# A change to a kernel

A Trainium2 kernel in raw Bass. Each change is traced through the code before it is run; then its result is given, and at the end why.

## The inputs

From the reference program:

~~~python
kernel_name = 'mk_prb_d1_jaxref_r4_65530d'
_drawn_inputs = setup_inputs
def setup_inputs(seed: int=0):
    np.random.seed(seed)
    _w = jnp.asarray
    def _L0_attn_setup():
        import jax, jax.numpy as jnp
        import numpy as np
        B, S, D_MODEL, N_HEADS = (2, 512, 512, 16)
        HEAD_DIM = D_MODEL // N_HEADS
        ROPE_BASE = 10000.0
        def _rope_cos_sin(seq_len, head_dim, dtype):
            inv_freq = 1.0 / ROPE_BASE ** (jnp.arange(0, head_dim, 2, dtype=jnp.float32) / head_dim)
            t = jnp.arange(seq_len, dtype=jnp.float32)
            freqs = jnp.outer(t, inv_freq)
            emb = jnp.concatenate([freqs, freqs], axis=-1)
            return (jnp.cos(emb).astype(dtype), jnp.sin(emb).astype(dtype))
        def _rotate_half(x):
            half = x.shape[-1] // 2
            return jnp.concatenate([-x[..., half:], x[..., :half]], axis=-1)
        def _apply_rope(q, k):
            cos, sin = _rope_cos_sin(q.shape[2], q.shape[3], q.dtype)
            cos = cos[None, None]
            sin = sin[None, None]
            q = q * cos + _rotate_half(q) * sin
            k = k * cos + _rotate_half(k) * sin
            return (q, k)
        key = jax.random.key(seed)
        kx, kq, kk, kv, ko = jax.random.split(key, 5)
        s = 1.0 / np.sqrt(D_MODEL)
        return {'x': jax.random.normal(kx, (B, S, D_MODEL), dtype=jnp.float32), 'Wq': jax.random.normal(kq, (D_MODEL, D_MODEL), dtype=jnp.float32) * s, 'Wk': jax.random.normal(kk, (D_MODEL, D_MODEL), dtype=jnp.float32) * s, 'Wv': jax.random.normal(kv, (D_MODEL, D_MODEL), dtype=jnp.float32) * s, 'Wo': jax.random.normal(ko, (D_MODEL, D_MODEL), dtype=jnp.float32) * s}
    _L0_attn_in = _L0_attn_setup()
    def _L0_ffn_setup():
        import jax, jax.numpy as jnp
        import numpy as np
        NUM_EXPERTS_PER_TOK = 2
        key = jax.random.key(seed)
        k1, k2, k3, k4 = jax.random.split(key, 4)
        B, S, D, O, E = (4, 512, 512, 512, 8)
        x = jax.random.normal(k1, (B, S, D), dtype=jnp.float32)
        gate_w = jax.random.normal(k2, (E, D), dtype=jnp.float32) * (1.0 / np.sqrt(D))
        expert_w = jax.random.normal(k3, (E, O, D), dtype=jnp.float32) * (1.0 / np.sqrt(D))
        expert_b = jax.random.normal(k4, (E, O), dtype=jnp.float32) * 0.01
        return {'x': x, 'gate_w': gate_w, 'expert_w': expert_w, 'expert_b': expert_b}
    _L0_ffn_in = _L0_ffn_setup()
    _d = {'L0_attn_x': _L0_attn_in['x'], 'L0_attn_Wq': _L0_attn_in['Wq'], 'L0_attn_Wk': _L0_attn_in['Wk'], 'L0_attn_Wv': _L0_attn_in['Wv'], 'L0_attn_Wo': _L0_attn_in['Wo'], 'L0_ffn_gate_w': _L0_ffn_in['gate_w'], 'L0_ffn_expert_w': _L0_ffn_in['expert_w'], 'L0_ffn_expert_b': _L0_ffn_in['expert_b']}
    _x0 = _d['L0_attn_x']
    _d['L0_attn_x'] = jax.random.normal(jax.random.fold_in(jax.random.key(seed), 1), (8, 512, 512), dtype=_x0.dtype)
    del _x0
    return _d
def setup_inputs(seed=0):
    import zlib
    import numpy as np
    out = dict(_drawn_inputs(seed))
    spreads = {}
    factors = {'L0_ffn_expert_b': 8.0}
    for name, (base, spread) in spreads.items():
        noise = np.random.default_rng([zlib.crc32(name.encode()), seed]).standard_normal(out[name].shape)
        drawn = base * np.exp(spread * noise) if base else spread * noise
        out[name] = jnp.asarray(drawn.astype(out[name].dtype))
    for name, factor in factors.items():
        out[name] = (out[name] * factor).astype(out[name].dtype)
    return out
~~~

## The kernel

This version passes the check below. Parts that the changes do not touch are left out, as marked.

~~~python
import numpy as np
import concourse.bass as bass
from concourse import mybir
F32 = mybir.dt.float32
F16 = mybir.dt.float16
BF16 = mybir.dt.bfloat16
I32 = mybir.dt.int32
ALU = mybir.AluOpType
ACT = mybir.ActivationFunctionType
AX = mybir.AxisListType
P = 128
EXP_ONE = 1 << 23
# ... lines 13 to 17 left out
class Steps:
    def __init__(self, engine, sem):
        self.engine, self.sem, self.n, self.before = engine, sem, 0, 0
    def link(self, ins, wait=None):
        self.n += 1
        ins.then_inc(self.sem, 1)
        (wait or type(self.engine).wait_ge)(self.engine, self.sem, self.before + self.n)
    def enter(self, per_turn):
        self.outside, self.per_turn = self.n, per_turn
    def turn(self, i):
        self.n, self.before = 0, self.outside + i * self.per_turn
    def leave(self, turns):
        assert self.n == self.per_turn, (self.n, self.per_turn)
        self.n, self.before = self.outside + turns * self.per_turn, 0
def moe_attention_layer(nc, x, w_all, gate, bias, trig, small, out):
    B, S, D = x.shape
    NM = w_all.shape[0]
    E = gate.shape[2]
    NQ = NM - E
    C = D // P
    J = S // P
    T = B * S
    NT = T // P
    NTILE = -(-(2 * NT + E - 1) // 4) * 4
    NCOL = E * NT + 8
    HG = 4
    G = D // P
    HD = P // HG
    N = B * G
    x_v = x.rearrange("b (j p) d -> b p j d", p=P)
    x_t = x.rearrange("b (j p) d -> (b j) p d", p=P)
# ... lines 49 to 54 stand in the diff
        size = int(np.prod(shape[1:])) * (2 if dtype in (F16, BF16) else 4)
        o = place[0] if offset is None else offset
        t = nc.alloc_sbuf_tensor_at(name, shape, dtype, offset=o)
        place[0] = o + (size + 31 & ~31)
        return t
    ident16 = at("ident16", [P, P], F16)
    before16 = at("before16", [P, P], F16)
    ones16 = at("ones16", [P, P], F16)
    ident32 = at("ident32", [P, P], F32)
# ... lines 64 to 76 left out
    factors = at("factors", [P, 3], F32)
# ... lines 78 to 111 left out
    w_att = at("w_att", [P, NQ, 2, C, D], F16)
# ... lines 113 to 130 left out
    past = at("past", [P, NTILE, E], F32)
    n_past = at("n_past", [P, NTILE], F32)
    t_past = at("t_past", [P, NTILE], F32)
# ... lines 134 to 140 stand in the diff
    place[0] = moe0 - 4 * E * D
    trig_sb = at("trig_sb", [P, 2, S], F32)
    plain = [at(f"plain_{n}", [P, S], F32) for n in "qk"]
    turned = [at(f"turned_{n}", [P, S], F32) for n in "qk"]
    qk_hl = [at(f"{n}_hl", [P, 2, S], F16) for n in "qk"]
    v_sb = [at(f"v_sb{u}", [P, J, P], F32) for u in range(2)]
    p_sb = [at(f"p_sb{u}", [P, 2, S], F32) for u in range(2)]
    o_sb = at("o_sb", [P, S], F32)
    sum_sb = [at(f"sum_sb{u}", [P, D], F32) for u in range(2)]
    y_in = [at(f"y_in{u}", [P, 2, D], F32) for u in range(2)]
    idx_y = [at(f"idx_y{u}", [P, 2], I32) for u in range(2)]
# ... lines 152 to 158 stand in the diff
        return psum[:, BANK_S + 2 * u:BANK_S + 2 * u + 2, :]
    def half(bank):
        return banks[bank].bitcast(F16)
    def sem(name):
        return nc.alloc_semaphore(name)
    const_in, gate_in, table_zero = sem("const_in"), sem("gate_in"), sem("table_zero")
    x_loaded = [sem("x_loaded0"), sem("x_loaded1")]
    w_loaded = [sem("w_loaded0"), sem("w_loaded1")]
    xn_stored = [sem("xn_stored0"), sem("xn_stored1")]
    dve_own, pool_own = sem("dve_own"), sem("pool_own")
    consts_made = sem("consts_made")
    amax_done, amax_everywhere, scale_done = sem("amax_done"), sem("amax_everywhere"), sem("scale_done")
    w_hi_done, w_lo_done = sem("w_hi_done"), sem("w_lo_done")
    var_done, std_done, xn_done, x_hi_done, x_lo_done = (sem(n) for n in ("var_done", "std_done", "xn_done", "x_hi_done", "x_lo_done"))
    xt_done, xT_copied, gate_done, logit_read = (sem(n) for n in ("xt_done", "xT_copied", "gate_done", "logit_read"))
    chosen_done, rank_done, rank_read, target_done = (sem(n) for n in ("chosen_done", "rank_done", "rank_read", "target_done"))
    scattered = [sem("scattered0"), sem("scattered1")]
    gap_done, gap_exp, w12_done, tiles_done, table_loaded, bias_loaded = (sem(n) for n in ("gap_done", "gap_exp", "w12_done", "tiles_done", "table_loaded", "bias_loaded"))
    slots_final = sem("slots_final")
    gathered = [sem(f"gathered{u}") for u in range(4)]
    xg_turned, xgT_copied, y_done, y_scaled = (sem(n) for n in ("xg_turned", "xgT_copied", "y_done", "y_scaled"))
    y_stored = [sem(f"y_stored{u}") for u in range(4)]
    waited_apart = sem("waited_apart")
    trig_in, qk_summed, qk_rotated, qk_roped, qk_hi, qk_lo = (sem(n) for n in ("trig_in", "qk_summed", "qk_rotated", "qk_roped", "qk_hi", "qk_lo"))
    q_stacked = [sem(f"q_stacked{u}") for u in range(2)]
    k_stacked = [sem(f"k_stacked{u}") for u in range(2)]
    v_summed, v_read, factors_done = sem("v_summed"), sem("v_read"), sem("factors_done")
    scores_done, shift_done, exp_done, pt_turned = (sem(n) for n in ("scores_done", "shift_done", "exp_done", "pt_turned"))
    pt_copied = [sem(f"pt_copied{u}") for u in range(2)]
# ... lines 188 to 193 stand in the diff
    def scale_ops(dve, own, m, at=None):
        own.link(dve.tensor_scalar(expo[:, m].bitcast(F32), amax_all[:, m if at is None else at], 2.0 ** -60, None, ALU.max))
        own.link(dve.tensor_scalar(expo[:, m], expo[:, m], 0x7F800000, None, ALU.bitwise_and))
        own.link(dve.tensor_scalar(up[:, m], expo[:, m], -1.0, float((254 + LOG_W) * EXP_ONE), ALU.mult, ALU.add))
        return dve.tensor_scalar(down[:, m], expo[:, m], float(-(LOG_W + LOG_X) * EXP_ONE), None, ALU.add)
# ... lines 199 to 202 left out
    BANK_S, BANK_PT, BANK_MISC = 0, 4, 6
    BANK_Q, BANK_O = BANK_MISC, BANK_MISC + 1
    UNITS = 2 * J
    PT_FILLS = 13
    FILL_R = 2
# ... lines 208 to 228 left out
    with block:
        @block.sync
        def _(sp):
# ... lines 232 to 255 left out
            sp.wait_ge(w_lo_done, E + 1)
            sp.wait_ge(xt_done, NT)
            sp.wait_ge(target_done, B)
            for u in range(2):
                sp.wait_ge(xn_stored[u], 16 * (B // 2))
            sp.dma_start(bias_all[:], bias.unsqueeze(0).broadcast_to([P, E, D])).then_inc(bias_loaded, 16)
            for m in range(NQ):
                if m >= 2:
                    sp.wait_ge(w_lo_done, E + m)
                sp.dma_start(wq_in[m % 2][:], w_all[E + m]).then_inc(w_loaded[m % 2], 16)
            for u in range(2):
                sp.wait_ge(scattered[u], 16 * J * B)
            sp.dma_start(tok_of[:], slot_table.rearrange("(p c) o -> p (c o)", p=P)).then_inc(table_loaded, 16)
            sp.wait_ge(tiles_done, 1)
            def store_y(s, u):
                sp.wait_ge(y_scaled, s + 1)
                sp.dma_start(y_rows[bass.ds(s * P, P), :], y_sb[u][:]).then_inc(y_stored[u], 16)
            with sp.Fori(0, NTILE // 4) as i:
                for u in range(4):
                    store_y(4 * i + u, u)
            for u in range(4):
                sp.wait_ge(y_stored[u], 16 * (NTILE // 4))
# ... lines 278 to 330 stand in the diff
        def _(pool):
            own = Steps(pool, pool_own)
            own.link(pool.memset(zero_i[:], 0))
            own.link(pool.memset(ident16[:], 0.0))
            own.link(pool.memset(ident32[:], 0.0))
# ... lines 336 to 385 left out
            def gather(s, u, turn, first=False):
                col = pool.value_load(exp_col[0:1, 1, bass.ds(s, 1)], min_val=0, max_val=NCOL - 1)
                if not first:
                    pool.wait_ge(gathered[u], 16 * turn)
                    pool.wait_ge(xg_turned, s - 3)
                own.link(pool.tensor_copy(idx[u][:], tok_of[:, bass.ds(col, 1)]), wait_apart)
# ... lines 392 to 400 left out
            own.leave(NTILE // 4 - 1)
            def rope(what, n):
                w = 2 * n + what
                pool.wait_ge(qk_rotated, w + 1)
                own.link(pool.tensor_tensor(turned[what][:], turned[what][:], trig_sb[:, 1, :], ALU.mult))
                pool.tensor_tensor(plain[what][:], plain[what][:], turned[what][:], ALU.add).then_inc(qk_roped, 1)
# ... lines 407 to 436 stand in the diff
                pool.wait_ge(y_stored[u], 16 * (NTILE // 4))
            for what in range(2):
# ... lines 439 to 458 stand in the diff
            act.activation(gate_hl[:, :, 0:E], gate_f[:], ACT.Identity, scale=up[:, GM:GM + 1].bitcast(F32)).then_inc(w_hi_done, 1)
            def batch(b, u, half_b, first=False):
                act.wait_ge(var_done, b + 1)
                act.activation(std[:], var_eps[:], ACT.Sqrt).then_inc(std_done, 1)
                act.wait_ge(xn_done, b + 1)
                if not first:
                    act.wait_ge(xn_stored[u], 16 * half_b)
                    act.wait_ge(xt_done, J * (b - 1))
                act.activation(x_hl[u][:, :, 0, :], x_n[:], ACT.Copy).then_inc(x_hi_done, 1)
                act.wait_ge(scale_done, b + 2)
                act.activation(w_exp[:, bass.ds(b, 1), 0, :, :].rearrange("p m c d -> p (m c) d"), w_in[u][:], ACT.Identity,
                               scale=up[:, bass.ds(b, 1)].bitcast(F32)).then_inc(w_hi_done, 1)
                for j in range(J):
                    act.wait_ge(xt_done, J * b + j + 1)
                    act.activation(xT[:, :, bass.ds(b * S + j * P, P)],
                                   half(BANK_XT + j).rearrange("p (c t) -> p c t", t=P), ACT.Copy).then_inc(xT_copied, 1)
# ... lines 475 to 486 left out
            def copy_xgT(s, u, first=False):
# ... lines 488 to 490 left out
                act.activation(x_gT[u][:], half(u).rearrange("p (c t) -> p c t", t=P), ACT.Copy).then_inc(xgT_copied, 1)
# ... lines 492 to 494 left out
            with act.Fori(1, NTILE // 2) as i:
                for u in range(2):
                    copy_xgT(2 * i + u, u)
# ... lines 498 to 506 stand in the diff
                    act.wait_ge(pv_done, n - 1)
                act.activation(v_sb[g % 2][:], banks[BANK_O][:].rearrange("p (j d) -> p j d", j=J), ACT.Copy,
                               scale=2.0 ** -LOG_V).then_inc(v_read, 1)
            def exps(b, g, k, free=True):
                n, i, pair = G * b + g, k // 2, k % 2
                W = (i + 1) * P
                act.wait_ge(shift_done, UNITS * n + k + 1)
# ... lines 514 to 516 left out
                for h in range(2):
                    last = act.activation(p_sb[k % 2][:, h, 0:W], banks[BANK_S + 2 * (k % 2) + h][:, 0:W], ACT.Exp,
                                          bias=shift[:, k % 2, h:h + 1], scale=factors[:, 0:1],
                                          accum_out=den[g % 2][:, i, 2 * pair + h:2 * pair + h + 1])
                last.then_inc(exp_done, 1)
            def copy_pt(b, g, k, a):
                n = G * b + g
                bank = pt_bank(g, a)
# ... lines 525 to 531 stand in the diff
                    copy_pt(b, g, 7, 1)
                exps(b, g, 1, prev)
                if prev:
                    bank = pt_bank(g, FILL_R)
                    act.wait_ge(pt_turned, fill(n, FILL_R) + 1)
                    if not (isinstance(n, int) and n == 1):
                        act.wait_ge(o_lo, n - 1)
                    act.activation(o_sb[:], banks[BANK_PT + bank][:], ACT.Copy).then_inc(pt_copied[bank], 1)
# ... lines 540 to 551 stand in the diff
                    act.wait_ge(pv_done, n)
# ... lines 553 to 559 stand in the diff
                copy_pt(b, g, 5, 10)
                exps(b, g, 7)
                copy_pt(b, g, 6, 12)
                if nxt:
                    take_v(n + 1, g + 1, prev)
            act.wait_ge(y_scaled, NTILE)
            for what in range(2):
                high_qk(what, 0)
# ... lines 568 to 586 stand in the diff
            def ranks(b, v, first=False):
                bank = banks[BANK_RANK + v]
                pe.wait_ge(chosen_done, b + 1)
                if not first:
                    pe.wait_ge(rank_read, b - 1)
                for j in range(J + 1):
                    o = bank[:, j * E:(j + 1) * E]
                    for k in range(j + (j < J)):
                        now = pe.matmul(o, before16[:] if k == j else ones16[:], chosen[:, k * E:(k + 1) * E],
                                        start=k == 0, stop=k == min(j, J - 1))
                now.then_inc(rank_done, 1)
            def turn_x(b, u, first=False):
                pe.wait_ge(x_lo_done, b + 1)
                for j in range(J):
                    if not first:
                        pe.wait_ge(xT_copied, J * (b - 1) + j + 1)
                    for c in range(2 * C):
                        now = pe.transpose(half(BANK_XT + j)[:, c * P:(c + 1) * P],
                                           x_hl[u][:, j, c // C, c % C * P:(c % C + 1) * P], ident16[:])
                    now.then_inc(xt_done, 1)
            def gate_logits(b, v, first=False):
                bank = banks[BANK_GATE + v]
# ... lines 609 to 611 left out
                for j in range(J):
# ... lines 613 to 617 left out
                    for c in range(1, C):
                        now = pe.matmul(o, xT[:, c, toks], gate_hl[:, c, :], start=False, stop=c == C - 1)
# ... lines 620 to 638 left out
            def turn_xg(s, u4, u2, turn, first=False):
# ... lines 640 to 642 left out
                for c in range(2 * C):
                    now = pe.transpose(half(u2)[:, c * P:(c + 1) * P], x_g[u4][:, c * P:(c + 1) * P], ident16[:])
                now.then_inc(xg_turned, 1)
            def expert(s, u, first=False):
# ... lines 647 to 651 left out
                for c in range(C):
                    for xp, wp in ((0, 0), (0, 1), (1, 0)):
                        now = pe.matmul(banks[4 + u][:], x_gT[u][:, xp * C + c, :],
# ... lines 655 to 672 left out
            def scores(b, g, k, free=True):
                n, i, pair = G * b + g, k // 2, k % 2
                W = (i + 1) * P
                if free:
                    pe.wait_ge(exp_done, UNITS * n + k - 1)
# ... lines 678 to 683 left out
            def turn_p(b, g, k):
                n = G * b + g
                pe.wait_ge(exp_done, UNITS * (n - 1 if k == 7 else n) + k + 1)
                for a in fills(k):
                    bank = pt_bank(g, a)
                    wait = fills_up_to(bank, b, g, a) - 1
                    if not isinstance(wait, int) or wait > 0:
                        pe.wait_ge(pt_copied[bank], wait)
                    blocks, _, _ = part(k, a)
# ... lines 693 to 705 stand in the diff
                                         pT[:, h, j, j * P:S], start=j == 0, stop=j == J - 1)
                last.then_inc(pv_done, 1)
                bank = pt_bank(g, FILL_R)
                pe.wait_ge(rden_done, n)
# ... lines 710 to 716 stand in the diff
                pieces = []
                for c in range(C):
                    for m, (xp, wp) in enumerate(PASSES):
                        def piece(c=c, m=m, xp=xp, wp=wp):
                            if c == 0 and m == 0 and free:
                                for s_, v_ in free:
                                    pe.wait_ge(s_, v_)
                            now = pe.matmul(banks[BANK_Q][:], w_att[:, what, wp, c, g * P:(g + 1) * P],
                                            xT[:, xp * C + c, bass.ds(b * S, S)],
                                            start=c == 0 and m == 0, stop=c == C - 1 and m == 2)
                            if c == C - 1 and m == 2:
                                now.then_inc(qk_summed, 1)
                        pieces.append(piece)
                return pieces
            def project_v(b, g, free):
                pieces = []
                for j in range(J):
                    for m, (xp, wp) in enumerate(PASSES):
                        def piece(j=j, m=m, xp=xp, wp=wp):
                            if j == 0 and m == 0 and free:
                                for s_, v_ in free:
                                    pe.wait_ge(s_, v_)
                            for c in range(C):
                                now = pe.matmul(banks[BANK_O][:, j * P:(j + 1) * P], xT[:, xp * C + c, bass.ds(b * S + j * P, P)],
                                                w_att[:, 2, wp, c, g * P:(g + 1) * P],
                                                start=m == 0 and c == 0, stop=m == 2 and c == C - 1)
                            if j == J - 1 and m == 2:
# ... lines 744 to 750 stand in the diff
                        def piece(c=c, m=m, xp=xp, wp=wp):
                            if c == 0 and m == 0:
# ... lines 753 to 821 stand in the diff
            own = Steps(dve, dve_own)
            own.link(dve.memset(gap[:], 0.0))
# ... lines 824 to 828 left out
            scale_ops(dve, own, bass.ds(GM, 1)).then_inc(scale_done, 1)
            dve.wait_ge(w_hi_done, 1)
            dve.scalar_tensor_tensor(gate_hl[:, :, E:2 * E], gate_f[:], up[:, GM:GM + 1].bitcast(F32), gate_hl[:, :, 0:E],
                                     ALU.mult, ALU.subtract).then_inc(w_lo_done, 1)
            def normalise(b, u, half_b, first=False):
                dve.wait_ge(x_loaded[u], 16 * (half_b + 1))
                for j in range(J):
                    now = dve.bn_stats(stats[:, j, :], x_in[u][:, j, :])
                own.link(now, wait_apart)
                for j in range(J):
                    now = dve.bn_aggr(mean_var[:, j, :], stats[:, j, :])
                own.link(now)
                dve.tensor_scalar(var_eps[:], mean_var[:, :, 1], EPS, None, ALU.add).then_inc(var_done, 1)
# ... lines 842 to 852 left out
                for j in range(J):
                    now = dve.tensor_scalar(x_n[:, j, :], x_in[u][:, j, :], mean_var[:, j, 0:1], rstd[:, j:j + 1],
# ... lines 855 to 991 left out
            dve.tensor_scalar(factors[:, 2:3], factors[:, 2:3], 2.0 ** (LOG_V + LOG_X), None, ALU.mult).then_inc(factors_done, 1)
# ... lines 993 to 997 left out
            def rotate(what, n, first=False):
# ... lines 999 to 1003 left out
                dve.tensor_tensor(plain[what][:], banks[BANK_Q][:], trig_sb[:, 0, :], ALU.mult).then_inc(qk_rotated, 1)
            def shifts(b, g, k):
                n, i = G * b + g, k // 2
                W = (i + 1) * P
                dve.wait_ge(scores_done, UNITS * n + k + 1)
                own.link(dve.tensor_reduce(out=top[:, k % 2, :], in_=s_banks(k % 2)[:, :, 0:W], axis=AX.X, op=ALU.max))
                dve.tensor_scalar(shift[:, k % 2, :], top[:, k % 2, :], factors[:, 1:2], None, ALU.mult).then_inc(shift_done, 1)
            def copy_pt(b, g, k, a):
                bank = pt_bank(g, a)
                dve.wait_ge(pt_turned, fill(G * b + g, a) + 1)
                _, view, to = part(k, a)
# ... lines 1015 to 1031 stand in the diff
                own.link(dve.scalar_tensor_tensor(sum_sb[u][:], y_in[u][:, 0, :], w12[:, 0, bass.ds(w, 1)], sum_sb[u][:], ALU.mult, ALU.add))
                dve.scalar_tensor_tensor(sum_sb[u][:], y_in[u][:, 1, :], w12[:, 1, bass.ds(w, 1)], sum_sb[u][:], ALU.mult, ALU.add)\
                    .then_inc(sum_done, 1)
            def attention_step(b, g, prev=True, nxt=True, sums=True):
                n = G * b + g
                if prev:
                    reciprocals(n, g)
                shifts(b, g, 0)
                if prev:
                    copy_pt(b, g, 7, 0)
                shifts(b, g, 1)
                if prev:
                    dve.wait_ge(pv_done, n)
                copy_pt(b, g, 0, 3)
                shifts(b, g, 2)
                if prev:
                    normalise_o(b, g)
                if nxt:
                    rotate(0, n + 1)
                copy_pt(b, g, 1, 4)
                shifts(b, g, 3)
                copy_pt(b, g, 2, 5)
                for k, a in ((4, None), (5, 7), (6, 9), (7, 11)):
                    shifts(b, g, k)
                    if k == 4 and nxt:
# ... lines 1057 to 1082 stand in the diff
    a = {k: np.asarray(v) for k, v in inputs.items()}
    x = a["L0_attn_x"]
    B, S, D = x.shape
    E = a["L0_ffn_gate_w"].shape[0]
    J, C, T = S // P, D // P, B * S
# ... lines 1088 to 1113 left out
~~~

## The check

Each version is built for the chip and then run in the instruction-level simulator with its race detector on. The run must end, and the outputs must be finite and agree with the reference within bounds. A version can fail by a data race, a semaphore race, a deadlock, NaN or inf, wrong values, a read of memory that it has not written, or a refusal by the build. The simulator fills memory that was never written with NaN and refuses most reads of bytes that still belong to an earlier tile. The race detector takes semaphore waits and drains, with what follows from them, as order. Queue order serves between TensorE's matmuls and transposes, except in the row-tile case below; on another engine it does not order a compute instruction's write after an earlier compute instruction's read, whatever the distance. It also counts as data races, when nothing orders them, two engines on one PSUM bank and 32-partition quadrant, reads included; two matmuls from different row tiles of one tiling mode into one bank and quadrant; and two Pool instructions in which different Q7 cores both read or both write the same 16 partitions, the cores being counted from each operand's start partition. A wait on an engine's compute instruction covers its earlier compute instructions. Most reads of SBUF or PSUM bytes last written under another tensor's name are refused, padding included.

## Change 1, to the kernel above

~~~diff
--- before.py
+++ after.py
@@ -49,6 +49,7 @@
     out_t = out.rearrange("b (j p) d -> (b j) p d", p=P)
     xn_rows = nc.dram_tensor("xn_rows", (T, 2 * D), F16, kind="Internal").ap()
     slot_table = nc.dram_tensor("slot_table", (P * NCOL, 1), I32, kind="Internal").ap()
+    qk_rows = nc.dram_tensor("qk_rows", (2, 2, P, 2, S), F16, kind="Internal").ap()
     y_rows = nc.dram_tensor("y_rows", (NTILE * P, D), F32, kind="Internal").ap()
     place = [nc.sbuf_base + 127 & ~127]
     def at(name, shape, dtype, offset=None):
@@ -134,7 +135,7 @@
     t_col = at("t_col", [P, NTILE], F32)
     place[0] = end_common
     pT = at("pT", [P, HG, J, S], F32)
-    o_hl = at("o_hl", [P, G, 2, S], F16)
+    o_hl = [at(f"o_hl{u}", [P, G, 2, S], F16) for u in range(2)]
     q_stack = [at(f"q_stack{u}", [P, HG, S], F16) for u in range(2)]
     k_stack = [at(f"k_stack{u}", [P, HG, S], F16) for u in range(2)]
     assert place[0] <= after_exp
@@ -152,7 +153,8 @@
     top = at("top", [P, 2, 2], F32)
     shift = at("shift", [P, 2, 2], F32)
     den = [at(f"den{u}", [P, J, HG], F32) for u in range(2)]
-    rden = at("rden", [P, J, HG, HD], F32)
+    rden = at("rden", [P, J, HG, 1], F32)
+    rden_wide = at("rden_wide", [P, J, HG, HD], F32)
     psum = nc.alloc_psum_tensor("psum", [P, 8, 512], F32)
     banks = [psum[:, i, :] for i in range(8)]
     def s_banks(u):
@@ -188,6 +190,7 @@
     rden_done, pv_done, o_read, o_hi, o_lo = (sem(n) for n in ("rden_done", "pv_done", "o_read", "o_hi", "o_lo"))
     wo_done, wo_read, sum_done = (sem(n) for n in ("wo_done", "wo_read", "sum_done"))
     x_again = [sem(f"x_again{u}") for u in range(2)]
+    qk_stored = [sem("q_stored"), sem("k_stored")]
     y_back = [sem(f"y_back{u}") for u in range(2)]
     out_stored = [sem(f"out_stored{u}") for u in range(2)]
     BANK_XT, BANK_GATE, BANK_RANK = 0, 4, 6
@@ -278,53 +281,46 @@
             sp.wait_ge(y_scaled, NTILE)
             sp.dma_start(trig_sb[:], trig).then_inc(trig_in, 16)
             sp.wait_ge(y_done, NTILE)
-            def stack(what, n, g, first):
+            def stack(what, n, g, first=False):
                 stacks, done, order = ((q_stack, q_stacked, (0, 1, 0, 1)), (k_stack, k_stacked, (0, 0, 1, 1)))[what]
                 u = g % 2
                 wait_apart(sp, qk_lo, 2 * n + what + 1)
+                sp.dma_start(qk_rows[u, what], qk_hl[what][:]).then_inc(qk_stored[what], 16)
                 if not first:
                     sp.wait_ge(scores_done, UNITS * (n - 1))
-                for h in range(HG):
-                    for place_no, half_no in enumerate(order):
-                        sp.dma_start(stacks[u][place_no * HD:(place_no + 1) * HD, h, :],
-                                     qk_hl[what][h * HD:(h + 1) * HD, half_no, :]).then_inc(done[u], 16)
-            def store_out(w, u):
+                sp.wait_ge(qk_stored[what], 16 * (n + 1))
+                for place_no, half_no in enumerate(order):
+                    sp.dma_start(stacks[u][place_no * HD:(place_no + 1) * HD, :, :],
+                                 qk_rows[u, what].rearrange("(h p) f s -> f p h s", p=HD)[half_no]).then_inc(done[u], 16)
+            def load_x(w, u):
+                sp.dma_start(sum_sb[u][:], x_t[bass.ds(w, 1)].rearrange("w p d -> p (w d)")).then_inc(x_again[u], 16)
+            def store_out(w, u, stores=None):
                 sp.wait_ge(sum_done, w + 1)
                 sp.dma_start(out_t[bass.ds(w, 1)].rearrange("w p d -> p (w d)"), sum_sb[u][:]).then_inc(out_stored[u], 16)
+                if stores is not None:
+                    sp.wait_ge(out_stored[u], 16 * stores)
+                    load_x(w + 2, u)
             def attention_step(b, g, first=False, last=False, sums=True):
                 n = G * b + g
                 if not last:
                     for what in range(2):
                         stack(what, n + 1, g + 1, first)
-                if sums and g == 0:
-                    finish_batch(b - 1)
-            def finish_batch(b, first=False):
-                for j in range(J):
-                    u = j % 2
-                    if j >= 2:
-                        store_out(J * b + j - 2, u)
-                        sp.wait_ge(out_stored[u], 16 * (b * (J // 2) + j // 2))
-                    elif not first:
-                        sp.wait_ge(out_stored[u], 16 * (b * (J // 2)))
-                    sp.dma_start(sum_sb[u][:], x_t[bass.ds(J * b + j, 1)].rearrange("w p d -> p (w d)")).then_inc(x_again[u], 16)
-                for j in range(J - 2, J):
-                    store_out(J * b + j, j % 2)
+                if sums:
+                    store_out(J * (b - 1) + g, g % 2, J // 2 * (b - 1) + g // 2 + 1)
             for what in range(2):
                 stack(what, 0, 0, True)
             for g in range(G):
                 attention_step(0, g, first=g == 0, sums=False)
-            for g in range(G):
-                n = G + g
-                for what in range(2):
-                    stack(what, n + 1, g + 1, False)
-                if g == 0:
-                    finish_batch(0, True)
-            with sp.Fori(2, B - 1) as b:
-                for g in range(G):
-                    attention_step(b, g)
+            for w in range(2):
+                load_x(w, w)
+            with sp.Fori(0, B // 2 - 1) as i:
+                for u in range(2):
+                    for g in range(G):
+                        attention_step(2 * i + 1 + u, g)
             for g in range(G):
                 attention_step(B - 1, g, last=g == G - 1)
-            finish_batch(B - 1)
+            for j in range(J):
+                store_out(NT - J + j, j % 2, (NT - J + j) // 2 + 1 if j < J - 2 else None)
             for u in range(2):
                 sp.wait_ge(out_stored[u], 16 * (NT // 2))
         @block.gpsimd
@@ -407,30 +403,28 @@
             def low_qk(what, n):
                 pool.wait_ge(qk_hi, 2 * n + what + 1)
                 pool.tensor_tensor(qk_hl[what][:, 1, :], plain[what][:], qk_hl[what][:, 0, :], ALU.subtract).then_inc(qk_lo, 1)
-            def low_o(n, g):
+            def low_o(n, u, g):
                 pool.wait_ge(o_hi, n + 1)
-                pool.tensor_tensor(o_hl[:, g, 1, :], o_sb[:], o_hl[:, g, 0, :], ALU.subtract).then_inc(o_lo, 1)
-            def gather_y(b, j, first=False):
-                u, w = j % 2, J * b + j
-                if not (first and j < 2):
+                pool.tensor_tensor(o_hl[u][:, g, 1, :], o_sb[:], o_hl[u][:, g, 0, :], ALU.subtract).then_inc(o_lo, 1)
+            def gather_y(w, u, first=False):
+                if not first:
                     pool.wait_ge(sum_done, w - 1)
                 own.link(pool.tensor_copy(idx_y[u][:], slots[:, :, bass.ds(w, 1)].rearrange("p k w -> p (k w)")), wait_apart)
                 for k in range(2):
                     pool.indirect_dma_start(y_in[u][:, k, :], None, y_rows, bass.IndirectOffsetOnAxis(ap=idx_y[u][:, k:k + 1], axis=0))\
                         .then_inc(y_back[u], 16)
-            def attention_step(b, g, prev=True, nxt=True, sums=True, first_sums=False):
+            def attention_step(b, u, g, prev=True, nxt=True, sums=True):
                 n = G * b + g
                 if nxt:
                     rope(0, n + 1)
                 if prev:
-                    low_o(n - 1, (g - 1) % G)
+                    low_o(n - 1, u if g else 1 - u, (g - 1) % G)
                 if nxt:
                     low_qk(0, n + 1)
                     rope(1, n + 1)
                     low_qk(1, n + 1)
-                if sums and g == 0:
-                    for j in range(J):
-                        gather_y(b - 1, j, first_sums)
+                if sums:
+                    gather_y(J * (b - 1) + g + 2, g % 2)
             pool.wait_ge(trig_in, 16)
             pool.wait_ge(slots_final, 1)
             for u in range(4):
@@ -439,20 +433,21 @@
                 rope(what, 0)
                 low_qk(what, 0)
             for g in range(G):
-                attention_step(0, g, prev=g > 0, sums=False)
+                attention_step(0, 0, g, prev=g > 0, sums=False)
+            for w in range(2):
+                gather_y(w, w, True)
+            own.enter(2 * (2 * G + J))
+            with pool.Fori(0, B // 2 - 1) as i:
+                own.turn(i)
+                for u in range(2):
+                    for g in range(G):
+                        attention_step(2 * i + 1 + u, 1 - u, g)
+            own.leave(B // 2 - 1)
             for g in range(G):
-                attention_step(1, g, first_sums=True)
-            own.enter(2 * G + J)
-            with pool.Fori(2, B - 1) as b:
-                own.turn(b - 2)
-                for g in range(G):
-                    attention_step(b, g)
-            own.leave(B - 3)
-            for g in range(G):
-                attention_step(B - 1, g, nxt=g < G - 1)
-            low_o(N - 1, G - 1)
-            for j in range(J):
-                gather_y(B - 1, j)
+                attention_step(B - 1, 1, g, nxt=g < G - 1)
+            low_o(N - 1, 1, G - 1)
+            for j in range(2, J):
+                gather_y(NT - J + j, j % 2)
         @block.scalar
         def _(act):
             act.wait_ge(scale_done, 1)
@@ -498,9 +493,6 @@
             def high_qk(what, n):
                 act.wait_ge(qk_roped, 2 * n + what + 1)
                 act.activation(qk_hl[what][:, 0, :], plain[what][:], ACT.Copy).then_inc(qk_hi, 1)
-            def stacked(what, b, g):
-                done = (q_stacked, k_stacked)[what][g % 2]
-                act.wait_ge(done, 16 * 4 * HG * (b * (G // 2) + g // 2 + 1))
             def take_v(n, g, prev):
                 act.wait_ge(v_summed, n + 1)
                 if prev:
@@ -525,7 +517,9 @@
                 act.wait_ge(pt_turned, fill(n, a) + 1)
                 _, view, to = part(k, a)
                 act.activation(to, view(banks[BANK_PT + bank]), ACT.Copy).then_inc(pt_copied[bank], 1)
-            def attention_step(b, g, prev=True, nxt=True):
+            def high_o(n, u, g):
+                act.activation(o_hl[u][:, g, 0, :], o_sb[:], ACT.Copy).then_inc(o_hi, 1)
+            def attention_step(b, u, g, prev=True, nxt=True):
                 n = G * b + g
                 exps(b, g, 0, prev)
                 if prev:
@@ -540,12 +534,12 @@
                 exps(b, g, 2)
                 if prev:
                     act.wait_ge(o_read, n)
-                    if g == 1:
-                        act.wait_ge(wo_done, J * b)
-                    act.activation(o_hl[:, (g - 1) % G, 0, :], o_sb[:], ACT.Copy).then_inc(o_hi, 1)
+                    if g == 1 and not (isinstance(b, int) and b < 2):
+                        act.wait_ge(wo_done, J * (b - 1))
+                    high_o(n - 1, u if g else 1 - u, (g - 1) % G)
                 exps(b, g, 3)
                 if nxt:
-                    stacked(0, b, g)
+                    act.wait_ge(qk_stored[0], 16 * (n + 1))
                     high_qk(0, n + 1)
                 exps(b, g, 4)
                 if prev:
@@ -553,7 +547,7 @@
                 copy_pt(b, g, 3, 6)
                 exps(b, g, 5)
                 if nxt:
-                    stacked(1, b, g)
+                    act.wait_ge(qk_stored[1], 16 * (n + 1))
                     high_qk(1, n + 1)
                 copy_pt(b, g, 4, 8)
                 exps(b, g, 6)
@@ -568,19 +562,20 @@
             take_v(0, 0, False)
             act.wait_ge(factors_done, 1)
             for g in range(G):
-                attention_step(0, g, prev=g > 0)
-            with act.Fori(1, B - 1) as b:
-                for g in range(G):
-                    attention_step(b, g)
+                attention_step(0, 0, g, prev=g > 0)
+            with act.Fori(0, B // 2 - 1) as i:
+                for u in range(2):
+                    for g in range(G):
+                        attention_step(2 * i + 1 + u, 1 - u, g)
             for g in range(G):
-                attention_step(B - 1, g, nxt=g < G - 1)
+                attention_step(B - 1, 1, g, nxt=g < G - 1)
             copy_pt(B, 0, 7, 1)
             bank = pt_bank(0, FILL_R)
             act.wait_ge(pt_turned, fill(N, FILL_R) + 1)
             act.wait_ge(o_lo, N - 1)
             act.activation(o_sb[:], banks[BANK_PT + bank][:], ACT.Copy).then_inc(pt_copied[bank], 1)
             act.wait_ge(o_read, N)
-            act.activation(o_hl[:, G - 1, 0, :], o_sb[:], ACT.Copy).then_inc(o_hi, 1)
+            high_o(N - 1, 1, G - 1)
         @block.tensor
         def _(pe):
             pe.wait_ge(consts_made, 1)
@@ -693,13 +688,11 @@
                     for head, j, col in blocks:
                         last = pe.transpose(banks[BANK_PT + bank][:, col:col + P], p_sb[k % 2][:, head % 2, j * P:(j + 1) * P], ident32[:])
                     last.then_inc(pt_turned, 1)
-            def times_v(b, g, wo_tiles, nxt=True):
+            def times_v(b, g, nxt=True):
                 n = G * b + g
                 for bank in range(2):
                     pe.wait_ge(pt_copied[bank], fills_up_to(bank, b, g, 1))
                 pe.wait_ge(v_read, n + 1 if nxt else n)
-                if wo_tiles is not None:
-                    pe.wait_ge(wo_read, wo_tiles)
                 for j in range(J):
                     for h in range(HG):
                         last = pe.matmul(banks[BANK_O][h * HD:(h + 1) * HD, j * P:S], v_sb[(g - 1) % 2][:, j, h * HD:(h + 1) * HD],
@@ -710,7 +703,7 @@
                 pe.wait_ge(pt_copied[bank], fills_up_to(bank, b, g, FILL_R) - 1)
                 for i in range(J):
                     last = pe.transpose(banks[BANK_PT + bank][:, i * P:(i + 1) * P],
-                                        rden[:, i].rearrange("p h d -> p (h d)"), ident32[:])
+                                        rden_wide[:, i].rearrange("p h d -> p (h d)"), ident32[:])
                 last.then_inc(pt_turned, 1)
             PASSES = ((0, 0), (0, 1), (1, 0))
             def project_qk(what, b, g, free):
@@ -744,7 +737,7 @@
                                 now.then_inc(v_summed, 1)
                         pieces.append(piece)
                 return pieces
-            def project_out(b, j, free):
+            def project_out(b, u, j, bank, free):
                 pieces = []
                 for c in range(C):
                     for m, (xp, wp) in enumerate(PASSES):
@@ -753,69 +746,52 @@
                                 pe.wait_ge(o_lo, G * (b + 1))
                                 for s_, v_ in free:
                                     pe.wait_ge(s_, v_)
-                            now = pe.matmul(banks[BANK_MISC + j % 2][:], o_hl[:, c, xp, j * P:(j + 1) * P], w_att[:, 3, wp, c, :],
+                            now = pe.matmul(banks[bank][:], o_hl[u][:, c, xp, j * P:(j + 1) * P], w_att[:, 3, wp, c, :],
                                             start=c == 0 and m == 0, stop=c == C - 1 and m == 2)
                             if c == C - 1 and m == 2:
                                 now.then_inc(wo_done, 1)
                         pieces.append(piece)
                 return pieces
-            def out_tiles(b, n):
-                pieces = []
-                for j in range(J):
-                    free = [[(qk_rotated, 2 * n + 2)], [(v_read, n + 1)]][j] if j < 2 else [(wo_read, J * b + j - 1)]
-                    pieces += project_out(b, j, free)
-                return pieces
-            def attention_step(b, g, prev=True, nxt=True, sums=True):
+            def attention_step(b, u, g, prev=True, nxt=True, sums=True):
                 n = G * b + g
                 bq, gq = (b, g + 1) if g + 1 < G else (b + 1, 0)
-                fillers = [[] for _ in range(UNITS)]
+                qk, wo, vs = [], [], []
                 if nxt:
-                    q_free = [(qk_rotated, 2 * n + 2)]
-                    if sums and g == 1:
-                        q_free.append((wo_read, J * (b - 1) + J - 1))
-                    qs = project_qk(0, bq, gq, q_free)
-                    ks = project_qk(1, bq, gq, [(qk_rotated, 2 * n + 3)])
-                    vs = project_v(bq, gq, [(o_read, n)] if prev else [(v_read, 1)])
-                    qk = qs + ks
-                    fillers[0], fillers[2], fillers[3] = qk[:8], qk[8:12], qk[12:20]
-                    fillers[4], fillers[5], fillers[6], fillers[7] = qk[20:] + vs[:2], vs[2:5], vs[5:9], vs[9:]
-                if sums and g == 0:
-                    outs = out_tiles(b - 1, n + 1)
-                    tail = outs
-                else:
-                    tail = []
+                    qk = project_qk(0, bq, gq, [(qk_rotated, 2 * n + 2)]) + project_qk(1, bq, gq, [(qk_rotated, 2 * n + 3)])
+                    vs = project_v(bq, gq, [(wo_read, J * (b - 1) + g + 1)] if sums else [(o_read, n)] if prev else [(v_read, 1)])
+                if sums:
+                    wo = project_out(b - 1, 1 - u, g, BANK_O, [(o_read, n)])
+                fillers = [qk[:8], [], qk[8:14], qk[14:22], qk[22:] + wo[:6], wo[6:], vs[:6], vs[6:]]
+                for done in (q_stacked, k_stacked):
+                    pe.wait_ge(done[g % 2], 16 * 4 * (b * (G // 2) + g // 2 + 1))
                 for k in range(UNITS):
-                    if k == 0:
-                        for done in (q_stacked, k_stacked):
-                            pe.wait_ge(done[g % 2], 16 * 4 * HG * (b * (G // 2) + g // 2 + 1))
                     scores(b, g, k, not (isinstance(n, int) and n == 0 and k < 2))
                     if k == 1 and prev:
-                        times_v(b, g, J * (b - 1) + J if sums and g == 1 else None)
+                        times_v(b, g)
                     for piece in fillers[k]:
                         piece()
-                    if k == 0:
-                        if prev:
-                            turn_p(b, g, 7)
-                    else:
+                    if k > 0:
                         turn_p(b, g, k - 1)
-                for piece in tail:
-                    piece()
+                    elif prev:
+                        turn_p(b, g, 7)
             pe.wait_ge(xgT_copied, NTILE)
             pe.wait_ge(w_lo_done, NM + 1)
             for piece in project_qk(0, 0, 0, []) + project_qk(1, 0, 0, [(qk_rotated, 1)]) + project_v(0, 0, []):
                 piece()
             pe.wait_ge(y_scaled, NTILE)
             for g in range(G):
-                attention_step(0, g, prev=g > 0, sums=False)
-            with pe.Fori(1, B - 1) as b:
-                for g in range(G):
-                    attention_step(b, g)
+                attention_step(0, 0, g, prev=g > 0, sums=False)
+            with pe.Fori(0, B // 2 - 1) as i:
+                for u in range(2):
+                    for g in range(G):
+                        attention_step(2 * i + 1 + u, 1 - u, g)
             for g in range(G):
-                attention_step(B - 1, g, nxt=g < G - 1)
+                attention_step(B - 1, 1, g, nxt=g < G - 1)
             turn_p(B, 0, 7)
-            times_v(B, 0, None, nxt=False)
+            times_v(B, 0, nxt=False)
             for j in range(J):
-                for piece in project_out(B - 1, j, [(o_read, N)] if j < 2 else [(wo_read, J * (B - 1) + j - 1)]):
+                for piece in project_out(B - 1, 1, j, BANK_O if j % 2 == 0 else BANK_Q,
+                                         [(o_read, N), (qk_rotated, 2 * N)] if j < 2 else [(wo_read, J * (B - 1) + j - 1)]):
                     piece()
         @block.vector
         def _(dve):
@@ -1015,17 +991,18 @@
                 dve.tensor_copy(to, view(banks[BANK_PT + bank])).then_inc(pt_copied[bank], 1)
             def reciprocals(n, g):
                 dve.wait_ge(exp_done, UNITS * n)
-                dve.reciprocal(rden[:].rearrange("p j h d -> p (j h) d"), den[(g - 1) % 2][:].rearrange("p j h -> p (j h)").unsqueeze(2).broadcast_to([P, J * HG, HD])).then_inc(rden_done, 1)
+                own.link(dve.reciprocal(rden[:, :, :, 0], den[(g - 1) % 2][:]))
+                dve.tensor_copy(rden_wide[:], rden[:].broadcast_to([P, J, HG, HD])).then_inc(rden_done, 1)
             def normalise_o(b, g):
                 n, bank = G * b + g, pt_bank(g, FILL_R)
                 dve.wait_ge(pv_done, n)
                 dve.wait_ge(pt_copied[bank], fills_up_to(bank, b, g, FILL_R))
                 dve.tensor_tensor(o_sb[:], banks[BANK_O][:], o_sb[:], ALU.mult).then_inc(o_read, 1)
-            def add_up(b, j):
+            def add_up(b, j, bank):
                 u, w = j % 2, J * b + j
                 dve.wait_ge(wo_done, w + 1)
                 dve.wait_ge(x_again[u], 16 * (b * (J // 2) + j // 2 + 1))
-                dve.scalar_tensor_tensor(sum_sb[u][:], banks[BANK_MISC + u], factors[:, 2:3], sum_sb[u][:], ALU.mult, ALU.add)\
+                dve.scalar_tensor_tensor(sum_sb[u][:], banks[bank], factors[:, 2:3], sum_sb[u][:], ALU.mult, ALU.add)\
                     .then_inc(wo_read, 1)
                 dve.wait_ge(wo_read, w + 1)
                 dve.wait_ge(y_back[u], 32 * (b * (J // 2) + j // 2 + 1))
@@ -1057,26 +1034,26 @@
                         rotate(1, n + 1)
                     if a:
                         copy_pt(b, g, k - 1, a)
-                if sums and g == 0:
-                    for j in range(J):
-                        add_up(b - 1, j)
+                    if k == 5 and sums:
+                        add_up(b - 1, g, BANK_O)
             for what in range(2):
                 rotate(what, 0, True)
             for g in range(G):
                 attention_step(0, g, prev=g > 0, sums=False)
-            own.enter(G * UNITS + J)
-            with dve.Fori(1, B - 1) as b:
-                own.turn(b - 1)
-                for g in range(G):
-                    attention_step(b, g)
-            own.leave(B - 2)
+            own.enter(2 * (G * (UNITS + 1) + J))
+            with dve.Fori(0, B // 2 - 1) as i:
+                own.turn(i)
+                for b in (2 * i + 1, 2 * i + 2):
+                    for g in range(G):
+                        attention_step(b, g)
+            own.leave(B // 2 - 1)
             for g in range(G):
                 attention_step(B - 1, g, nxt=g < G - 1)
             reciprocals(N, 0)
             copy_pt(B, 0, 7, 0)
             normalise_o(B, 0)
             for j in range(J):
-                add_up(B - 1, j)
+                add_up(B - 1, j, BANK_O if j % 2 == 0 else BANK_Q)
 def kernel(**inputs):
     from concourse import bacc
     from concourse.bass_utils import run_bass_kernel_spmd
~~~

### Trace

1. Hunks in order.
 - DRAM `qk_rows` is added.
 - `o_hl` becomes two buffers.
 - `rden` shrinks and `rden_wide` is new.
 - `qk_stored` semaphores are added.
 - sp: `stack` goes through `qk_rows`, `store_out` also reloads x, and one output tile is handled per step.
 - Pool: `low_o` picks a buffer by `u`, one `gather_y` per step, loop of two batches.
 - act: waits `qk_stored`, `high_o` by `u`.
 - PE: `project_out` moves into BANK_O within each step, filler slices change, `wo_tiles` is dropped.
 - dve: `reciprocals` in two instructions, `add_up` at k == 5, new link count.

2. Space. B=8, S=D=512, C=J=G=HG=4, HD=32, NT=N=32. From `end_common`: pT is 4·4·512·4 = 32768 B; o_hl 2·8192 = 16384; q_stack 2·4096; k_stack 2·4096. The sum is 65536 B. The limit `after_exp` is set in left-out lines. `w_exp`, indexed `p m c d` with two halves in fp16 over E=8, takes 8·2·4·512·2 = 65536 B, so an overlay on it would hold exactly; where it starts is not printed. `rden` plus `rden_wide` grows by only 64 B.

3. `stack` shapes. Store: `qk_rows[u, what]` is [128,2,512], equal to `qk_hl[what]`. Load: the rearrange gives [2,32,4,512], and `[half_no]` leaves [32,4,512], equal to `stacks[u][32 rows, :, :]`. The SBUF side keeps its partitions in dim 0, and row h·32+p lands at (p, h), as the old per-head copies did. The load waits `qk_stored[what] >= 16*(n + 1)`, with one store per n: n=0 gives 16, n=31 gives 512. The Trainium skill says a DMA has landed only at its full count, and that is what is awaited.

4. Stack counts. Four loads per stack add 64; PE waits `16 * 4 * (b * (G // 2) + g // 2 + 1)`. For n=0 this is 64 on u=0; n=2 gives 128; n=31 gives 64·16 = 1024 on u=1. Could a later stack fill the count early? Stack n+2 first waits `scores_done >= 8*(n+1)`, which comes after PE passed its wait for n. No. The same wait protects the stacks being overwritten.

5. Is `qk_rows[u]` overwritten while loads of n-2 still read it? The store precedes the `scores_done` wait. It does follow `qk_lo` for n, which follows `high_qk` after `exps(3)` of step n-1, hence scores of step n-1, and PE had earlier waited for both stacks of n-2. At n=2 this needs scores of step 1, after PE's waits for stack 0. Closed.

6. `qk_hl` reuse. act in step n waits `qk_stored >= 16*(n+1)`, so stores 0..n have finished reading. Pool's low half follows `qk_hi`, so it inherits the order. The old `stacked` wait is no longer needed, since the stacks are loaded from DRAM.

7. `o_hl` parity. Batch 0 uses u=0; in the loop b=2i+1 passes u=1 and b=2i+2 passes 0; batch 7 passes 1. At g=0, `1 - u` names the previous batch's buffer. The first overwrite, at g == 1, waits `wo_done >= J*(b - 1)`: b=1 gives 0, b=2 gives 4 (batch 0 finished), b=7 gives 24 (through batch 5, same parity). Pool's lows follow through `o_hi`. PE reads `o_hl[1-u]` after `o_lo >= G*b`. Closed.

8. BANK_O in one step: `times_v` writes, `normalise_o` reads and raises `o_read` to n, wo waits `(o_read, n)`, `add_up` raises `wo_read` to J(b-1)+g+1, V projection waits that, `take_v` reads, and the next `times_v` waits `v_read n + 1`. Every handover between engines is awaited. In the last step (7,3) there is no V projection and the final `times_v` lacks a `wo_read` wait: can it meet dve's read of wo tile 27? It waits `pt_copied` for both banks up to fill 1. Fill 0 is dve's `copy_pt(B, 0, 7, 0)`, issued after that `add_up`, and a wait on an engine's compute instruction covers its earlier compute instructions. Closed.

9. Final tiles. j=0 and 2 use BANK_O, 1 and 3 BANK_Q, on both PE and dve. `(qk_rotated, 2 * N)` = 64 is the total rotation count. j=2 waits `wo_read >= 29`, the read of tile 28; j=3 waits 30. Correct.

10. Fillers. qk has 24 pieces: 8, 6, 8, 2. wo has 12 as 6+6, V 12 as 6+6. Now K's first piece, qk[12], sits in filler 2 and waits `qk_rotated 2n+3`, which is `rotate(0, n+1)`. Does dve need later PE work to get there? It needs scores(2), `turn_p(0)`, `times_v` and the reciprocal transpose, all issued before filler 2, and Q's last piece, issued in filler 2 ahead of K's first; act's copy of that fill needs only earlier work. PE stalls but no cycle arises.

11. wo in filler 4 at g=0 waits `o_lo n`. Pool needs `rope(0, n+1)` (Q finished in filler 2), then `o_hi` from act after exps(2). No later PE work. dve's `rotate(1)` at k=4 needs K's end, issued before wo. At k=5, dve's `copy_pt(4,7)` needs `turn_p(4)`, after filler 5, and then `add_up`; PE's V in filler 6 waits for that only. No cycle.

12. Sums. For step (b,g), w=4(b-1)+g. `gather_y` fetches w+2 after `sum_done >= w+1`, so y_in and idx_y of that parity are free. `store_out` waits `out_stored >= 16*(2(b-1)+g//2+1)`, then loads x for w+2. First: w=0,1 loaded before the loop. Middle (4,2): w=14, eight stores on u=0 give 128, then x 16. Last: j=0,1 load 30 and 31, j=2,3 only store; the end waits 256 per parity. Pool's tail gathers 30 and 31, since step (7,3) fetched 29. `x_again` and `y_back` counts match tile by tile. sp reaches x for w at step n-2, so `add_up` is not circular.

13. `reciprocals`: output [P,4,4] matches `den`; `own.link` waits before the broadcast copy reads. The Trainium skill says the DRAIN does not make a same-engine read-after-write safe, and here a semaphore does. The next step's write to `rden` comes after linked waits on later dve instructions, which cover the copy. `rden_wide` is rewritten only after dve waited `pt_copied` of the fill that PE made from it.

14. Link counts. Pool: 2 ropes + 1 gather per step over 8 steps = 24 = `2 * (2 * G + J)`. dve: 8 shifts + 1 reciprocal + 1 add_up over 8 steps = 80 = `2 * (G * (UNITS + 1) + J)`. Three turns cover batches 1 to 6, and `leave(B // 2 - 1)` = 3 agrees.

15. Weighing. The riskiest new access is wo in BANK_O between O and V; `(o_read, n)` and `(wo_read, J * (b - 1) + g + 1)` close it, and `copy_pt(B, 0, 7, 0)` closes the last step. What remains is the exact fit of 64 KiB against an unprinted `after_exp`. No fault was found, so a pass is forecast.

Verdict before the run: it passes the check (chance of passing: 84 in 100).

### Result

The version passed the check.

## Why change 1 passed

A near version deadlocked:

~~~text
DeadlockException: Deadlock detected!
simulate(): machine quiescent with 29 timeline(s) still parked — deadlock:
  core 0 I-10935: parked on SemWait { wait: SyncWait { sync_type: semaphore, id: 168, ant_name: Some("pt_turned"), wait_mode: sem_ge_imm, wait_value: Some(5), wait_reg: None }, receive_overhead_ns: 7 }
  core 0 I-1291: parked on SemWait { wait: SyncWait { sync_type: semaphore, id: 156, ant_name: Some("qk_hi"), wait_mode: sem_ge_imm, wait_value: Some(3), wait_reg: None }, receive_overhead_ns: 35 }
[cut]
~~~

From that version to this one:

~~~diff
--- before.py
+++ after.py
@@ -494,7 +494,4 @@
                 act.wait_ge(qk_roped, 2 * n + what + 1)
                 act.activation(qk_hl[what][:, 0, :], plain[what][:], ACT.Copy).then_inc(qk_hi, 1)
-            def stacked(what, b, g):
-                done = (q_stacked, k_stacked)[what][g % 2]
-                act.wait_ge(done, 16 * 4 * HG * (b * (G // 2) + g // 2 + 1))
             def take_v(n, g, prev):
                 act.wait_ge(v_summed, n + 1)
@@ -543,5 +540,5 @@
                 exps(b, g, 3)
                 if nxt:
-                    stacked(0, b, g)
+                    act.wait_ge(qk_stored[0], 16 * (n + 1))
                     high_qk(0, n + 1)
                 exps(b, g, 4)
@@ -551,5 +548,5 @@
                 exps(b, g, 5)
                 if nxt:
-                    stacked(1, b, g)
+                    act.wait_ge(qk_stored[1], 16 * (n + 1))
                     high_qk(1, n + 1)
                 copy_pt(b, g, 4, 8)
~~~

The change cuts the stack loads from 16 per q or k (4 heads by 4 places) to 4, so every wait on `q_stacked` and `k_stacked` had to shrink. It also makes `qk_hl` free once its store to `qk_rows` has landed, which is the event ACT now awaits: `act.wait_ge(qk_stored[0], 16 * (n + 1))`. At n=0 that is 16, and one store gives 16. PE's wait on the stacks drops `HG`: `16 * 4 * (b * (G // 2) + g // 2 + 1)` is 64, and four loads give 64.

The near version kept `stacked` on ACT with `16 * 4 * HG`. In step 0 it asks for 256 of `q_stacked[0]`, and stack 0 gives 64. The next stack on that semaphore, n=2, comes only after Q and K of step 1 have been made, which need ACT to go on. ACT therefore stops before `high_qk(0, 1)`.

The message fits: a wait for `qk_hi` at 3 is Pool's `low_qk(0, 1)`, since 2·1+0+1 = 3, and ACT's two earlier highs gave 2. The `pt_turned` wait at 5 is likely a downstream copy, because PE soon lacks `exp_done`; the fill numbering is left out. That the counts must agree follows from the code.

On a chip. No chip run of this version is shown, and a pass in the simulator leaves that open.

The trace in hindsight. The forecast was right. Step 6 decided it, with steps 3 and 4: it names the new `qk_stored` wait on ACT as what frees `qk_hl`, and step 4 counts 64 per stack against PE's wait. It did not weigh what the old 256 would have done. Step 2 rested on the left-out `after_exp` and guessed an overlay on `w_exp`; the result settles that the assertion holds, not where the buffers lie. Step 8 leans on fill order partly left out, and the simulator found no race there.

To carry over. When a change alters how many DMAs feed a semaphore, recompute every wait on it on every engine, and check that a reuse wait names the DMA that now reads the buffer.
